# Transformer layer: rotary causal attention, eight routed experts, shared expert

A Trainium2 kernel in raw Bass, and a series of changes to it. Each change is traced through the code, then its result is given.

The kernel runs in phases, `project`, `attend`, `mix` and `experts`, each with one instruction stream per engine. `project` makes rotary queries and keys split into three bf16 parts, and `attend` walks 16 units (batch times head group) through a ring of three slots, with 12 score steps per unit. `mix` adds the attention output, normalises, routes each token and scatters its row to its expert's region, while a shared expert fills `acc`. `experts` works through 40 slots of 128 rows in two alternating buffer halves, then fetches the results back, adds `acc` and normalises. Counting semaphores order the engines, in steps of 1 for compute instructions and 16 for DMAs.

## The inputs

The reference program's inputs, by name, type and shape:

~~~text
L0_attn_x: float32 [4, 1024, 256]
L0_attn_Wq: float32 [256, 256]
L0_attn_Wk: float32 [256, 256]
L0_attn_Wv: float32 [256, 256]
L0_attn_Wo: float32 [256, 256]
L0_ffn_ln_w: float32 [256]
L0_ffn_ln_b: float32 [256]
L0_ffn_router_w: float32 [256, 8]
L0_ffn_gate_w: float32 [8, 256, 512]
L0_ffn_up_w: float32 [8, 256, 512]
L0_ffn_down_w: float32 [8, 512, 256]
L0_ffn_sh_gate: float32 [256, 512]
L0_ffn_sh_up: float32 [256, 512]
L0_ffn_sh_down: float32 [512, 256]
~~~

## The kernel

This version passes the check below. Parts that the changes do not touch are left out, as marked.

~~~python
from contextlib import ExitStack
import concourse.bass as bass
from concourse import mybir
import numpy as np
F32 = mybir.dt.float32
BF16 = mybir.dt.bfloat16
I32 = mybir.dt.int32
ALU = mybir.AluOpType
ACT = mybir.ActivationFunctionType
X = mybir.AxisListType.X
P = 128
BATCH, SEQ, D = 4, 1024, 256
HEADS = 16
DK = D // HEADS
TOKENS = BATCH * SEQ
DC = D // P
BLOCK = 512
BT = BLOCK // P
BLOCKS = TOKENS // BLOCK
TILES = TOKENS // P
SEQ_TILES = SEQ // P
GROUP = 4
GROUPS = HEADS // GROUP
UNITS = BATCH * GROUPS
GD = GROUP * DK
THETA = 10000.0
EPS = 1e-5
NEG = -3.0e38
PARTS = 3
K_PART = [0, 0, 1, 1, 0, 2]
Q_PART = [0, 1, 0, 1, 2, 0]
ROWS = DK * len(K_PART)
ROWS_MAX = ROWS + PARTS
EXPERTS = 8
INNER = 512
IC = INNER // P
REGION = TOKENS + P
SLOTS = TILES + EXPERTS
def wait(eng, semaphore, value):
    if not isinstance(value, int) or value > 0:
        eng.wait_ge(semaphore, value)
def stand(eng, marker):
    eng.sem_inc(marker, 1)
class Bufs:
    def __init__(self, nc, ctx):
        self.nc, self.ctx = nc, ctx
    def sb(self, name, shape, dtype=F32):
        return self.ctx.enter_context(self.nc.sbuf_tensor(name, shape, dtype))
    def ps(self, name, shape, dtype=F32):
        return self.ctx.enter_context(self.nc.psum_tensor(name, shape, dtype))
    def sem(self, name):
        return self.ctx.enter_context(self.nc.semaphore(name))
def project(nc, io, keep, scratch):
    ident = keep["ident"]
    v_all = keep["v_all"]
    ROPE_TILES = 2 * DC
    with ExitStack() as ctx:
# ... lines 58 to 81 left out
        v_kept = b.sem("v_kept")
        raw_ready, cos_ready = b.sem("raw_ready"), b.sem("cos_ready")
        swap_ready, sin_ready, rot_ready = b.sem("swap_ready"), b.sem("sin_ready"), b.sem("rot_ready")
        high_ready, rest_ready, mid_ready, low_ready = (
            b.sem("high_ready"), b.sem("rest_ready"), b.sem("mid_ready"), b.sem("low_ready"))
        stored = [b.sem(f"stored{q}") for q in range(ROPE_TILES)]
        dve_stood = b.sem("dve_stood")
        x_blocks = io["x"].rearrange("(n t p) d -> n p t d", t=BT, p=P)
        block = ctx.enter_context(nc.Block())
        @block.sync
        def _(sp):
            for n, name in enumerate(["Wq", "Wk", "Wv", "Wo"]):
                sp.dma_start(w_raw[:, n], io[name].rearrange("(c p) d -> p c d", p=P)).then_inc(w_in, 16)
            sp.dma_start(cos[:], io["cos"]).then_inc(tables_in, 16)
            sp.dma_start(sin[:], io["sin"]).then_inc(tables_in, 16)
            def load_x(i, odd):
                wait(sp, x_turned, i - 1)
# ... lines 99 to 109 left out
            def step(batch):
                load_x(2 * batch + 1, 1)
                store(2 * batch, 0, batch)
                if not (isinstance(batch, int) and batch == BATCH - 1):
                    load_x(2 * batch + 2, 0)
                store(2 * batch + 1, 1, batch)
# ... lines 116 to 162 left out
            def step(batch):
                project_qk(2 * batch, 0)
                turn_x(2 * batch + 1, 1, batch)
                project_v(2 * batch, 0)
                project_qk(2 * batch + 1, 1)
                if not (isinstance(batch, int) and batch == BATCH - 1):
                    turn_x(2 * batch + 2, 0, batch + 1)
                project_v(2 * batch + 1, 1)
# ... lines 171 to 175 left out
        def _(act):
            def copy_weight(n):
                act.wait_ge(w_turned, n + 1)
                dst = w_t[:, n] if n < 3 else keep["wo_t"][:]
                nc.scalar.activation(dst, turn_ps[:, n % 2].rearrange("p (c o) -> p c o", c=DC), ACT.Copy,
                                     scale=DK ** -0.5 if n == 0 else 1.0).then_inc(w_kept, 1)
            for n in range(4):
                copy_weight(n)
# ... lines 184 to 209 left out
            def step(batch):
                rope(2 * batch, 0, batch)
                copy_xt(2 * batch + 1, 1)
                keep_v(2 * batch, 0, batch)
                rope(2 * batch + 1, 1, batch)
                if not (isinstance(batch, int) and batch == BATCH - 1):
                    copy_xt(2 * batch + 2, 0)
                keep_v(2 * batch + 1, 1, batch)
# ... lines 218 to 222 left out
        def _(dve):
# ... lines 224 to 228 left out
            def rope(i, odd):
                for s in range(ROPE_TILES + 2):
                    if s < ROPE_TILES:
                        k = ROPE_TILES * i + s
                        dve.wait_ge(raw_ready, k + 1)
                        wait(dve, rot_ready, k - 1)
                        stand(dve, dve_stood)
                        nc.vector.stream_shuffle(swapped[:, s % 2], raw[:, s % 2], swap).then_inc(swap_ready, 1)
                        dve.wait_ge(swap_ready, k + 1)
                        nc.vector.tensor_tensor(swapped[:, s % 2], swapped[:, s % 2],
                                                sin[:, odd * BLOCK:(odd + 1) * BLOCK],
                                                ALU.mult).then_inc(sin_ready, 1)
                    if s >= 2:
                        q = s - 2
# ... lines 243 to 245 left out
                    if s < ROPE_TILES:
# ... lines 247 to 249 left out
                        nc.vector.tensor_tensor(rot[:, s % 2], cosed[:, s % 2], swapped[:, s % 2],
                                                ALU.add).then_inc(rot_ready, 1)
            dve.wait_ge(tables_in, 32)
            copy_xt(0, 0)
            def step(batch):
                rope(2 * batch, 0)
                copy_xt(2 * batch + 1, 1)
                rope(2 * batch + 1, 1)
                if not (isinstance(batch, int) and batch == BATCH - 1):
                    copy_xt(2 * batch + 2, 0)
# ... lines 260 to 264 left out
        def _(pool):
            nc.gpsimd.memset(ident[:], 0.0).then_inc(ident_half, 1)
            pool.wait_ge(ident_half, 1)
            nc.gpsimd.affine_select(out=ident[:], in_=ident[:], compare_op=ALU.not_equal, fill=1.0, base=0,
                                    pattern=[[-1, P]], channel_multiplier=1).then_inc(ident_made, 1)
            pool.wait_ge(tables_in, 32)
            def step(batch):
                for odd in range(2):
                    i = 2 * batch + odd
                    for s in range(ROPE_TILES + 1):
                        if s < ROPE_TILES:
                            k = ROPE_TILES * i + s
                            pool.wait_ge(raw_ready, k + 1)
                            wait(pool, rot_ready, k - 1)
                            nc.gpsimd.tensor_tensor(cosed[:, s % 2], raw[:, s % 2],
                                                    cos[:, odd * BLOCK:(odd + 1) * BLOCK],
                                                    ALU.mult).then_inc(cos_ready, 1)
                        if s >= 1:
                            q = s - 1
                            k = ROPE_TILES * i + q
                            pool.wait_ge(high_ready, k + 1)
                            wait(pool, low_ready, k - 1)
                            nc.gpsimd.tensor_tensor(rest[:, q % 2], rot[:, q % 2], parts[:, q, 0],
                                                    ALU.subtract).then_inc(rest_ready, 1)
            step(0)
            with pool.Fori(1, BATCH - 1) as batch:
                step(batch)
            step(BATCH - 1)
def rope_tables():
# ... lines 294 to 297 left out
    return np.tile(np.cos(angle), (P // DK, 1)), np.tile(np.sin(angle) * sign, (P // DK, 1))
class Unit:
    RING = 3
    def __init__(self, i, slot, turn):
        self.i, self.slot, self.turn = i, slot, turn
    def ahead(self, k):
        return Unit(self.i + k, (self.slot + k) % self.RING, self.turn + (self.slot + k) // self.RING)
    def exists(self):
        return not isinstance(self.i, int) or self.i < UNITS
    @staticmethod
    def number(i):
        return Unit(i, i % Unit.RING, i // Unit.RING)
def each_unit(eng, step):
    step(Unit.number(0))
    with eng.Fori(0, (UNITS - 1) // Unit.RING - 1) as turn:
        for k in range(1, 1 + Unit.RING):
            step(Unit(turn * Unit.RING + k, k % Unit.RING, turn + k // Unit.RING))
    for i in range(UNITS - Unit.RING, UNITS):
        step(Unit.number(i))
def attend_plan():
    order = [[0, 3, 2, 1], [0, 4, 5, 6, 7, 1, 2, 3]]
    steps = [(c, mt, max(mt - BT * c, 0) * P) for c in range(2) for mt in order[c]]
    pieces = []
    for t in range(SEQ_TILES):
        for chunk in range(t // BT + 1):
            keys = min((t + 1) * P - chunk * BLOCK, BLOCK)
            heads = {P: 4, 2 * P: 2}.get(keys, 1)
            pieces += [(h, heads, t, chunk, keys) for h in range(0, GROUP, heads)]
    rest, early = [4, 1, 2, 3, 4, 4, 3, 3], [2, 4, 4, 4]
    assert sum(rest) + sum(early) == len(pieces) and len(rest + early) == len(steps)
    return steps, pieces, rest, early
def attend(nc, io, keep, scratch):
    ident, v_all = keep["ident"], keep["v_all"]
    RING = Unit.RING
    steps, pieces, rest, early = attend_plan()
    STEPS, PIECES, EARLY = len(steps), len(pieces), sum(early)
    DIAGONAL = [s for s, (c, mt, _) in enumerate(steps) if mt >= BT * c]
    STACK_DMAS = 2 * len(K_PART)
    with ExitStack() as ctx:
        b = Bufs(nc, ctx)
        k_stack = b.sb("k_stack", [P, RING, GROUP, SEQ], BF16)
        q_stack = b.sb("q_stack", [P, RING, GROUP, SEQ], BF16)
        probs = b.sb("probs", [P, RING, GROUP, BLOCK])
        v_ones = b.sb("v_ones", [P, RING, SEQ_TILES, GROUP, 2 * DK])
        maxima = b.sb("maxima", [P, RING, 2, GROUP, SEQ_TILES])
        neg_max = b.sb("neg_max", [GROUP * SEQ_TILES, P])
        neg_rest = b.sb("neg_rest", [GROUP * SEQ_TILES, P])
# ... lines 345 to 353 left out
        turn_ps = b.ps("turn_ps2", [P, BT, P])
        loaded = [b.sem(f"stacks_loaded{r}") for r in range(RING)]
        neg_loaded = b.sem("neg_loaded")
        consts_half, consts_made, k_ones = b.sem("consts_half"), b.sem("consts_made"), b.sem("k_ones")
        piece_done, piece_reduced = b.sem("piece_done"), b.sem("piece_reduced")
        combined, max_turned = b.sem("combined"), b.sem("max_turned")
        neg_copied, neg_split = b.sem("neg_copied"), b.sem("neg_split")
        v_grouped = b.sem("v_grouped")
        scores_done, exp_done, masked = b.sem("scores_done"), b.sem("exp_done"), b.sem("masked")
        pv_done, out_copied = b.sem("pv_done"), b.sem("out_copied")
        out_turned, recip_done, normed = b.sem("out_turned"), b.sem("recip_done"), b.sem("normed")
        heads_stored = [b.sem("heads_stored0"), b.sem("heads_stored1")]
        pool_stood = b.sem("pool_stood")
        block = ctx.enter_context(nc.Block())
        @block.sync
        def _(sp):
            def load(u):
                if not u.exists():
                    return
                wait(sp, scores_done, 2 * STEPS * (u.i - 2))
                for stack, part, src in ((k_stack, K_PART, scratch["qk"][1]), (q_stack, Q_PART, scratch["qk"][0])):
                    for e, n in enumerate(part):
                        sp.dma_start(stack[e * DK:(e + 1) * DK, u.slot],
                                     src[u.i, n].rearrange("(h d) t -> d h t", d=DK)).then_inc(loaded[u.slot], 16)
            def send_neg(u):
                if not u.exists():
# ... lines 380 to 391 left out
            def step(u):
                load(u.ahead(2))
                store_heads(u.ahead(-1), 1)
                store_heads(u, 0)
                send_neg(u.ahead(1))
# ... lines 397 to 401 left out
            for c in range(2):
                sp.wait_ge(heads_stored[c], 16 * UNITS)
        @block.tensor
        def _(pe):
            def find_max(u, first, count):
                if not u.exists():
                    return
                for n in range(first, first + count):
                    h0, heads, t, chunk, keys = pieces[n]
                    if n == 0:
                        pe.wait_ge(loaded[u.slot], 16 * STACK_DMAS * (u.turn + 1))
                    wait(pe, piece_reduced, PIECES * u.i + n - 1)
                    for k in range(heads):
# ... lines 415 to 473 left out
            def step(u):
                begun = PIECES - sum(rest)
                for s in range(STEPS):
                    if s == 2:
                        turn_out(u.ahead(-1), 1)
                    if s == 6:
                        turn_out(u, 0)
                    if s == 9:
                        turn_max(u.ahead(1))
                    score(u, s)
                    if s < len(rest):
                        find_max(u.ahead(1), begun, rest[s])
                        begun += rest[s]
                    else:
                        n = s - len(rest)
                        find_max(u.ahead(2), sum(early[:n]), early[n])
                    times_v(u if s else u.ahead(-1), (s - 1) % STEPS)
# ... lines 491 to 499 left out
        def _(act):
            def exp(u, s):
                c, mt, n0 = steps[s]
                wait(act, pv_done, STEPS * u.i + s - 2)
                for pair in range(2):
                    act.wait_ge(scores_done, 2 * (STEPS * u.i + s) + pair + 1)
                    nc.scalar.activation(probs[:, s % RING, 2 * pair:2 * pair + 2, n0:],
                                         scores_ps[:, pair, :, n0:], ACT.Exp).then_inc(exp_done, 1)
            def copy_out(u, c):
                if isinstance(u.i, int) and u.i < 0:
                    return
                act.wait_ge(pv_done, STEPS * u.i + (BT if c == 0 else STEPS))
                wait(act, out_turned, 2 * u.i + c - 1)
                nc.scalar.copy(out_t[:, c], out_ps[:]).then_inc(out_copied, 1)
            def negate(u):
                if not u.exists():
                    return
                act.wait_ge(max_turned, u.i + 1)
                wait(act, neg_split, 4 * u.i)
                nc.scalar.mul(neg_max[:], turn_ps[:GROUP * SEQ_TILES, 0], -1.0).then_inc(neg_copied, 1)
            def step(u):
                for s in range(STEPS):
                    if s == 1:
                        copy_out(u.ahead(-1), 1)
                    if s == 5:
                        copy_out(u, 0)
                    if s == 9:
                        negate(u.ahead(1))
                    exp(u, s)
            for e in range(EXPERTS):
                for name in ("gate", "up"):
                    act.dma_start(keep[name][:, e], io[f"{name}_w"][e].rearrange("(c p) n -> p c n", p=P)).then_inc(
                        keep["weights_in"], 16)
            negate(Unit.number(0))
            each_unit(act, step)
            copy_out(Unit.number(UNITS - 1), 1)
        @block.vector
        def _(dve):
            def reduce(u, first, count):
                if not u.exists():
                    return
                for n in range(first, first + count):
                    h0, heads, t, chunk, keys = pieces[n]
# ... lines 543 to 554 left out
            def normalise(u, c):
# ... lines 556 to 560 left out
                rows = turn_ps[:].rearrange("p t (h e) -> p t h e", h=GROUP)
                nc.vector.reciprocal(recip[:, c], rows[:, :, :, DK]).then_inc(recip_done, 1)
                dve.wait_ge(recip_done, k + 1)
                nc.vector.tensor_tensor(heads_out[:, c], rows[:, :, :, :DK],
                                        recip[:, c].unsqueeze(3).to_broadcast([P, BT, GROUP, DK]),
                                        ALU.mult).then_inc(normed, 1)
            def step(u):
                begun = PIECES - sum(rest)
                for s in range(STEPS):
                    if s == 3:
                        normalise(u.ahead(-1), 1)
                    if s == 7:
                        normalise(u, 0)
                    if s == 8:
                        combine(u.ahead(1))
                    if s < len(rest):
                        reduce(u.ahead(1), begun, rest[s])
                        begun += rest[s]
                    else:
                        n = s - len(rest)
                        reduce(u.ahead(2), sum(early[:n]), early[n])
# ... lines 582 to 588 left out
        def _(pool):
# ... lines 590 to 593 left out
            nc.gpsimd.affine_select(out=mask[:], in_=mask[:], compare_op=ALU.is_ge, fill=NEG, base=0,
                                    pattern=[[-1, P]], channel_multiplier=1).then_inc(consts_made, 1)
            def group_v(u):
                if not u.exists():
                    return
                wait(pool, pv_done, STEPS * (u.i - 2))
                stand(pool, pool_stood)
                nc.gpsimd.tensor_copy(v_ones[:, u.slot, :, :, :DK],
                                      v_all[:, u.i].rearrange("p t (h d) -> p t h d", h=GROUP)).then_inc(v_grouped, 1)
            def split_neg(u):
                if not u.exists():
                    return
                n = 4 * u.i
                pool.wait_ge(neg_copied, u.i + 1)
                wait(pool, neg_loaded, 16 * PARTS * u.i)
                stand(pool, pool_stood)
                nc.gpsimd.tensor_copy(neg_parts[:, 0], neg_max[:]).then_inc(neg_split, 1)
                pool.wait_ge(neg_split, n + 1)
                nc.gpsimd.tensor_tensor(neg_rest[:], neg_max[:], neg_parts[:, 0], ALU.subtract).then_inc(neg_split, 1)
                pool.wait_ge(neg_split, n + 2)
                stand(pool, pool_stood)
                nc.gpsimd.tensor_copy(neg_parts[:, 1], neg_rest[:]).then_inc(neg_split, 1)
                pool.wait_ge(neg_split, n + 3)
                nc.gpsimd.tensor_tensor(neg_parts[:, 2], neg_rest[:], neg_parts[:, 1], ALU.subtract).then_inc(neg_split, 1)
            def drop_later_keys(u, s):
                c, mt, n0 = steps[s]
                pool.wait_ge(exp_done, 2 * (STEPS * u.i + s) + 2)
                stand(pool, pool_stood)
                tile = probs[:, s % RING, :, n0:n0 + P]
                nc.gpsimd.affine_select(out=tile, in_=tile, compare_op=ALU.is_ge, fill=0.0, base=0,
                                        pattern=[[0, GROUP], [1, P]], channel_multiplier=-1).then_inc(masked, 1)
            def step(u):
                for s in range(STEPS):
                    if s in DIAGONAL:
                        drop_later_keys(u, s)
                    if s == 8:
                        group_v(u.ahead(1))
                    if s == 9:
                        split_neg(u.ahead(1))
# ... lines 633 to 635 left out
            each_unit(pool, step)
def by_batch(eng, step):
    step(0)
    with eng.Fori(1, BATCH - 1) as batch:
        step(batch)
    step(BATCH - 1)
def mix(nc, io, keep, scratch):
    ident, wo_t, acc = keep["ident"], keep["wo_t"], keep["acc"]
    chosen_all, rank_all, counts = keep["chosen_all"], keep["rank_all"], keep["counts"]
    with ExitStack() as ctx:
# ... lines 646 to 700 left out
        gate_done, up_done, silu_made, hidden_made = (
            b.sem("gate_done"), b.sem("up_done"), b.sem("silu_made"), b.sem("hidden_made"))
        hidden_turned, hidden_t_kept, down_done, added = (
            b.sem("hidden_turned"), b.sem("hidden_t_kept"), b.sem("down_done"), b.sem("added"))
        block = ctx.enter_context(nc.Block())
        x_blocks = io["x"].rearrange("(n t p) d -> n p t d", t=BT, p=P)
        dve_stood, pool_stood = b.sem("dve_stood"), b.sem("pool_stood")
        VEC_STEPS = 16
        @block.sync
        def _(sp):
            def load(i, batch, odd):
                wait(sp, xf_made, i - 1)
                wait(sp, heads_turned, i - 1)
                sp.dma_start(res[:, odd], x_blocks[i]).then_inc(res_in[odd], 16)
                for g in range(GROUPS):
                    sp.dma_start(heads[:, odd, :, g], scratch["heads"][batch * GROUPS + g, odd].rearrange(
                        "p (t e) -> p t e", t=BT)).then_inc(heads_in[odd], 16)
            load(0, 0, 0)
            sp.dma_start(sh_gate[:], io["sh_gate"].rearrange("(c p) n -> p c n", p=P)).then_inc(ffn_in, 16)
            sp.dma_start(sh_up[:], io["sh_up"].rearrange("(c p) n -> p c n", p=P)).then_inc(ffn_in, 16)
            sp.dma_start(sh_down[:], io["sh_down"].rearrange("(c p) n -> p c n", p=P)).then_inc(ffn_in, 16)
            for e in range(EXPERTS):
                sp.dma_start(keep["down"][:, e], io["down_w"][e].rearrange("(c p) n -> p c n", p=P)).then_inc(
                    keep["down_in"], 16)
            def step(batch):
                load(2 * batch + 1, batch, 1)
                if not (isinstance(batch, int) and batch == BATCH - 1):
                    load(2 * batch + 2, batch + 1, 0)
            by_batch(sp, step)
        @block.tensor
        def _(pe):
# ... lines 732 to 763 left out
            def count_ranks(i, batch, odd):
# ... lines 765 to 770 left out
                last.then_inc(ranked, 1)
            def gate(i, t, odd):
                pe.wait_ge(xf_t_kept, i + 1)
                wait(pe, silu_made, BT * i + t - 1)
# ... lines 775 to 777 left out
                last.then_inc(gate_done, 1)
            def up(i, t, odd):
                wait(pe, hidden_made, BT * i + t - 1)
                for c in range(DC):
# ... lines 782 to 791 left out
            def down(i, t):
                pe.wait_ge(hidden_t_kept, BT * i + t + 1)
                wait(pe, added, BT * i + t)
                for c in range(IC):
                    last = nc.tensor.matmul(down_ps[:], hidden_t[:, t % 2, c * P:(c + 1) * P], sh_down[:, c],
# ... lines 797 to 802 left out
                def front(part):
                    if nxt is not None:
                        part(i + 1, nxt, 1 - odd)
# ... lines 806 to 826 left out
            def step(batch):
                block_step(2 * batch, 0, batch)
                last = isinstance(batch, int) and batch == BATCH - 1
                block_step(2 * batch + 1, 1, None if last else batch + 1)
# ... lines 831 to 836 left out
        def _(act):
            act.dma_start(router[:], io["router_w"].rearrange("(c p) n -> p c n", p=P)).then_inc(small_in, 16)
            act.dma_start(ln_w[:], io["ln_w"].partition_broadcast(P)).then_inc(small_in, 16)
            act.dma_start(ln_b[:], io["ln_b"].partition_broadcast(P)).then_inc(small_in, 16)
            def keep_heads(i, batch, odd):
                act.wait_ge(heads_turned, i + 1)
# ... lines 843 to 879 left out
            def step(batch):
                block_step(2 * batch, 0, batch)
                last = isinstance(batch, int) and batch == BATCH - 1
                block_step(2 * batch + 1, 1, None if last else batch + 1)
# ... lines 884 to 888 left out
        def _(dve):
# ... lines 890 to 892 left out
                instruction.then_inc(front_step, 1)
                dve.wait_ge(front_step, VEC_STEPS * i + state["n"])
            def take_moments(i, source):
                for t in range(BT):
                    last = nc.vector.bn_stats(stats[:, t], source[:, t])
                link(i, last)
                stand(dve, dve_stood)
                for t in range(BT):
                    last = nc.vector.bn_aggr(moments[:, t], stats[:, t])
                last.then_inc(moments_made, 1)
            def add_heads(i, batch, odd):
                state["n"] = 0
                dve.wait_ge(wo_done, i + 1)
                dve.wait_ge(res_in[odd], 16 * (batch + 1))
                link(i, nc.vector.tensor_tensor(
                    res[:, odd].rearrange("p t d -> p (t d)"), front_ps[:].rearrange("p c n -> p (c n)"),
                    res[:, odd].rearrange("p t d -> p (t d)"), ALU.add))
                wait(dve, rstd_made, 2 * i)
                take_moments(i, res[:, odd])
            def norm_first(i, batch, odd):
                dve.wait_ge(rstd_made, 2 * i + 1)
                wait(dve, added, BT * (i - 1))
                for t in range(BT):
                    last = nc.vector.tensor_scalar(x1[:, odd, t], res[:, odd, t], moments[:, t, 0:1],
# ... lines 917 to 930 left out
            def choose(i, batch, odd):
# ... lines 932 to 948 left out
                wait(dve, row_made, i)
                nc.vector.tensor_scalar(score[:, 1], score[:, 0], 0.5, 0.5, ALU.mult, ALU.add).then_inc(score_made, 1)
            def find_place(i, batch, odd):
                dve.wait_ge(ranked, i + 1)
# ... lines 953 to 965 left out
            def times_up(i, t):
                dve.wait_ge(silu_made, BT * i + t + 1)
                dve.wait_ge(up_done, BT * i + t + 1)
                wait(dve, hidden_turned, BT * i + t - 1)
                nc.vector.tensor_tensor(hidden[:, t % 2], silu[:, t % 2], up_ps[:, t % 2],
                                        ALU.mult).then_inc(hidden_made, 1)
            def add_shared(i, t, odd):
                dve.wait_ge(down_done, BT * i + t + 1)
                nc.vector.scalar_tensor_tensor(acc[:, BT * i + t], x1[:, odd, t], 2.0, down_ps[:],
                                               ALU.mult, ALU.add).then_inc(added, 1)
            def block_step(i, odd, nxt):
                def front(part):
                    if nxt is not None:
                        part(i + 1, nxt, 1 - odd)
                times_up(i, 0)
                times_up(i, 1)
# ... lines 982 to 992 left out
            def step(batch):
                block_step(2 * batch, 0, batch)
                last = isinstance(batch, int) and batch == BATCH - 1
                block_step(2 * batch + 1, 1, None if last else batch + 1)
# ... lines 997 to 1005 left out
        def _(pool):
# ... lines 1007 to 1011 left out
            pool.wait_ge(const_step, 4)
            nc.gpsimd.tensor_copy(number[:], number_i[:]).then_inc(const_step, 1)
            nc.gpsimd.affine_select(out=before[:], in_=before[:], compare_op=ALU.is_gt, fill=0.0, base=0,
                                    pattern=[[1, P]], channel_multiplier=-1).then_inc(const_step, 1)
            pool.wait_ge(const_step, 6)
            def make_rstd(i, which):
                k = 2 * i + which
                pool.wait_ge(moments_made, k + 1)
                stand(pool, pool_stood)
                nc.gpsimd.tensor_scalar(var_eps[:], moments[:, :, 1], EPS, None, ALU.add).then_inc(pool_step, 1)
                pool.wait_ge(pool_step, k + 1)
                nc.gpsimd.tensor_tensor(rstd[:], var_eps[:], minus_half[:], ALU.pow).then_inc(rstd_made, 1)
            def scatter(i, odd):
                pool.wait_ge(placed, i + 1)
                pool.wait_ge(row_made, i + 1)
                stand(pool, pool_stood)
                for t in range(BT):
                    nc.gpsimd.indirect_dma_start(
                        scratch["rows"], bass.IndirectOffsetOnAxis(place_i[:, odd, t:t + 1], 0),
                        row[:, t], None).then_inc(scattered, 16)
            def front(i, odd):
                make_rstd(i, 0)
                make_rstd(i, 1)
                scatter(i, odd)
            def step(batch):
                front(2 * batch + 1, 1)
                if not (isinstance(batch, int) and batch == BATCH - 1):
                    front(2 * batch + 2, 0)
            front(0, 0)
            by_batch(pool, step)
            pool.wait_ge(scattered, 16 * BT * BLOCKS)
def experts(nc, io, keep, scratch, out):
    ident, acc, gate_w, up_w, down_w = keep["ident"], keep["acc"], keep["gate"], keep["up"], keep["down"]
    chosen_all, rank_all, counts = keep["chosen_all"], keep["rank_all"], keep["counts"]
    IN = 3
    with ExitStack() as ctx:
        b = Bufs(nc, ctx)
        zeros = b.sb("zeros", [P, D])
        lane_i = b.sb("lane_i", [P, EXPERTS], I32)
        tail = b.sb("tail", [P, EXPERTS])
        tail_i = b.sb("tail_i", [P, EXPERTS], I32)
# ... lines 1053 to 1058 left out
        slot_i = b.sb("slot_i", [P, SLOTS], I32)
        slot = b.sb("slot", [P, SLOTS])
        begun = b.sb("begun", [P, SLOTS, EXPERTS])
        owner = b.sb("owner", [P, SLOTS])
        base = b.sb("base", [P, SLOTS])
        owner_i = b.sb("owner_i", [P, SLOTS], I32)
        source_i = b.sb("source_i", [P, SLOTS], I32)
        fetch = b.sb("fetch", [P, TILES])
        fetch_wide = b.sb("fetch_wide", [P, TILES, EXPERTS])
        fetch_i = b.sb("fetch_i", [P, 2, BT], I32)
        rows = b.sb("rows_in", [P, IN, D])
        rows_t = b.sb("rows_t", [P, 2, D])
        silu = b.sb("silu_e", [P, 2, INNER])
        hidden = b.sb("hidden_e", [P, 2, INNER])
        hidden_t = b.sb("hidden_t_e", [P, 2, INNER])
        result = b.sb("result", [P, 2, D])
        fetched = b.sb("fetched", [P, 2, BT, D])
# ... lines 1076 to 1088 left out
        tail_made = b.sem("tail_made")
        rows_in = [b.sem(f"rows_in{r}") for r in range(2)]
        rows_turned, rows_t_kept = b.sem("rows_turned"), b.sem("rows_t_kept")
        gate_done, up_done, silu_made, hidden_made = (
# ... lines 1093 to 1095 left out
        result_stored = [b.sem("result_stored0"), b.sem("result_stored1")]
        fetch_made, fetched_in = b.sem("fetch_made"), [b.sem("fetched_in0"), b.sem("fetched_in1")]
        summed, moments_made, pool_step, rstd_made, final_made = (
            b.sem("summed"), b.sem("moments_made_e"), b.sem("pool_step_e"), b.sem("rstd_made_e"), b.sem("final_made"))
        stats_made = b.sem("stats_made")
        out_stored = [b.sem("out_stored0"), b.sem("out_stored1")]
        dve_stood, pool_stood = b.sem("dve_stood"), b.sem("pool_stood")
        block = ctx.enter_context(nc.Block())
        out_blocks = out.rearrange("(n t p) d -> n p t d", t=BT, p=P)
        def by_pair(eng, step):
            step(0)
            with eng.Fori(1, SLOTS // 2 - 1) as pair:
                step(pair)
            step(SLOTS // 2 - 1)
        def inside(j):
            return not isinstance(j, int) or j < SLOTS
        @block.sync
        def _(sp):
            def load(j, odd, pair):
                if inside(j):
                    wait(sp, rows_turned, j - 1)
                    start = sp.value_load(source_i[0:1, bass.ds(j, 1)], min_val=0,
                                          max_val=EXPERTS * REGION - P)
                    sp.dma_start(rows[:, odd], scratch["rows"][bass.ds(start, P)]).then_inc(rows_in[odd], 16)
            def store(j, odd):
                sp.wait_ge(result_made, j + 1)
                sp.dma_start(scratch["results"][bass.ds(j * P, P)], result[:, odd]).then_inc(result_stored[odd], 16)
            sp.wait_ge(tails_set, 16 * EXPERTS)
            sp.wait_ge(tables_made, 1)
            load(0, 0, 0)
            load(1, 1, 0)
            def step(pair):
                load(2 * pair + 2, 0, pair + 1)
                store(2 * pair, 0)
                load(2 * pair + 3, 1, pair + 1)
                store(2 * pair + 1, 1)
            by_pair(sp, step)
            def store_out(batch):
                for odd in range(2):
                    i = 2 * batch + odd
                    sp.wait_ge(final_made, i + 1)
                    sp.dma_start(out_blocks[i], final[:, odd]).then_inc(out_stored[odd], 16)
            by_batch(sp, store_out)
            for odd in range(2):
                sp.wait_ge(out_stored[odd], 16 * BATCH)
        @block.tensor
        def _(pe):
            def turn_rows(j, odd, pair):
                if not inside(j):
                    return
                pe.wait_ge(rows_in[odd], 16 * (pair + 1))
                wait(pe, rows_t_kept, j)
                for c in range(DC):
# ... lines 1149 to 1176 left out
            def step(pair):
                for odd in range(2):
                    j = 2 * pair + odd
                    product(j + 1, 1 - odd, gate_w, gate_ps, silu_made, gate_done)
                    turn_hidden(j, odd)
                    product(j + 1, 1 - odd, up_w, up_ps, hidden_made, up_done)
                    down(j, odd)
                    turn_rows(j + 2, odd, pair + 1)
            pe.wait_ge(tables_made, 1)
            pe.wait_ge(keep["weights_in"], 16 * 2 * EXPERTS)
            pe.wait_ge(keep["down_in"], 16 * EXPERTS)
            turn_rows(0, 0, 0)
            turn_rows(1, 1, 0)
# ... lines 1190 to 1193 left out
        def _(act):
            def keep_rows(j, odd):
                if inside(j):
                    act.wait_ge(rows_turned, j + 1)
                    wait(act, up_done, j - 1)
                    nc.scalar.copy(rows_t[:, odd], rows_ps[:]).then_inc(rows_t_kept, 1)
            def make_silu(j, odd):
                if inside(j):
                    act.wait_ge(gate_done, j + 1)
                    wait(act, hidden_made, j - 1)
                    nc.scalar.activation(silu[:, odd], gate_ps[:, odd], ACT.Silu).then_inc(silu_made, 1)
            def keep_hidden(j, odd):
                act.wait_ge(hidden_turned, j + 1)
                wait(act, down_done, j - 1)
                nc.scalar.copy(hidden_t[:, odd], hidden_ps[:]).then_inc(hidden_t_kept, 1)
            def step(pair):
                for odd in range(2):
                    j = 2 * pair + odd
                    make_silu(j + 1, 1 - odd)
                    keep_hidden(j, odd)
                    keep_rows(j + 2, odd)
            keep_rows(0, 0)
            keep_rows(1, 1)
            make_silu(0, 0)
            by_pair(act, step)
        @block.vector
        def _(dve):
# ... lines 1221 to 1256 left out
            def times_up(j, odd):
                if inside(j):
# ... lines 1259 to 1261 left out
                    nc.vector.tensor_tensor(hidden[:, odd], silu[:, odd], up_ps[:, odd],
                                            ALU.mult).then_inc(hidden_made, 1)
            def keep_result(j, odd, pair):
                dve.wait_ge(down_done, j + 1)
                wait(dve, result_stored[odd], 16 * pair)
                nc.vector.tensor_copy(result[:, odd], down_ps[:]).then_inc(result_made, 1)
            def step(pair):
                for odd in range(2):
                    j = 2 * pair + odd
                    times_up(j + 1, 1 - odd)
                    keep_result(j, odd, pair)
            times_up(0, 0)
            by_pair(dve, step)
            def finish(batch):
                for odd in range(2):
                    i = 2 * batch + odd
                    if not (isinstance(batch, int) and batch == BATCH - 1 and odd):
                        wait(dve, fetched_in[1 - odd], 16 * BT * (batch + odd))
                        nc.vector.tensor_copy(fetch_i[:, 1 - odd],
                                              fetch[:, bass.ds(BT * i + BT, BT)]).then_inc(fetch_made, 1)
                    dve.wait_ge(fetched_in[odd], 16 * BT * (batch + 1))
                    flat = "p t d -> p (t d)"
                    nc.vector.tensor_tensor(fetched[:, odd].rearrange(flat), fetched[:, odd].rearrange(flat),
                                            acc[:, bass.ds(BT * i, BT)].rearrange(flat), ALU.add).then_inc(summed, 1)
                    dve.wait_ge(summed, i + 1)
                    for t in range(BT):
                        last = nc.vector.bn_stats(stats[:, t], fetched[:, odd, t])
                    last.then_inc(stats_made, 1)
                    dve.wait_ge(stats_made, i + 1)
                    stand(dve, dve_stood)
                    for t in range(BT):
                        last = nc.vector.bn_aggr(moments[:, t], stats[:, t])
                    last.then_inc(moments_made, 1)
                    dve.wait_ge(rstd_made, i + 1)
                    wait(dve, out_stored[odd], 16 * batch)
                    for t in range(BT):
                        last = nc.vector.tensor_scalar(final[:, odd, t], fetched[:, odd, t], moments[:, t, 0:1],
                                                       rstd[:, t:t + 1], ALU.subtract, ALU.mult)
                    last.then_inc(final_made, 1)
            nc.vector.tensor_copy(fetch_i[:, 0], fetch[:, 0:BT]).then_inc(fetch_made, 1)
            by_batch(dve, finish)
        @block.gpsimd
        def _(pool):
            nc.gpsimd.memset(zeros[:], 0.0).then_inc(pool_const, 1)
            nc.gpsimd.memset(ones_e[:], 1.0).then_inc(pool_const, 1)
            nc.gpsimd.iota(lane_i[:], pattern=[[REGION, EXPERTS]], base=0, channel_multiplier=1).then_inc(pool_const, 1)
            nc.gpsimd.iota(slot_i[:], pattern=[[1, SLOTS]], base=0, channel_multiplier=0).then_inc(pool_const, 1)
            nc.gpsimd.memset(minus_half[:], -0.5).then_inc(pool_const, 1)
            pool.wait_ge(pool_const, 5)
            pool.wait_ge(tail_made, 1)
            for e in range(EXPERTS):
                nc.gpsimd.indirect_dma_start(scratch["rows"], bass.IndirectOffsetOnAxis(tail_i[:, e:e + 1], 0),
                                             zeros[:], None).then_inc(tails_set, 16)
            for odd in range(2):
                pool.wait_ge(result_stored[odd], 16 * (SLOTS // 2))
            def fetch_block(i, odd):
                pool.wait_ge(fetch_made, i + 1)
                wait(pool, final_made, i - 1)
                stand(pool, pool_stood)
                for t in range(BT):
                    nc.gpsimd.indirect_dma_start(
                        fetched[:, odd, t], None, scratch["results"],
                        bass.IndirectOffsetOnAxis(fetch_i[:, odd, t:t + 1], 0)).then_inc(fetched_in[odd], 16)
            def make_rstd(i):
                pool.wait_ge(moments_made, i + 1)
                stand(pool, pool_stood)
                nc.gpsimd.tensor_scalar(var_eps[:], moments[:, :, 1], EPS, None, ALU.add).then_inc(pool_step, 1)
                pool.wait_ge(pool_step, i + 1)
                nc.gpsimd.tensor_tensor(rstd[:], var_eps[:], minus_half[:], ALU.pow).then_inc(rstd_made, 1)
            fetch_block(0, 0)
            def step(batch):
                fetch_block(2 * batch + 1, 1)
                make_rstd(2 * batch)
                if not (isinstance(batch, int) and batch == BATCH - 1):
                    fetch_block(2 * batch + 2, 0)
                make_rstd(2 * batch + 1)
            by_batch(pool, step)
def layer(nc, io, out):
    scratch = {
        "qk": [nc.dram_tensor(f"{n}_parts", [UNITS, PARTS, GD, SEQ], BF16).ap() for n in "qk"],
        "heads": nc.dram_tensor("heads_rows", [UNITS, 2, P, BT * GD], F32).ap(),
        "rows": nc.dram_tensor("expert_rows", [EXPERTS * REGION, D], F32).ap(),
        "results": nc.dram_tensor("expert_results", [SLOTS * P, D], F32).ap(),
# ... lines 1345 to 1366 left out
_INPUTS = {
# ... lines 1368 to 1372 left out
def kernel(**inputs):
# ... lines 1374 to 1380 left out
    io = {name: nc.dram_tensor(f"in_{name}", a.shape, mybir.dt.from_np(a.dtype), kind="ExternalInput").ap()
          for name, a in arrays.items()}
    out = nc.dram_tensor("out", [TOKENS, D], F32, kind="ExternalOutput").ap()
# ... lines 1384 to 1387 left out
~~~

## The check

Each version is built for the chip and then run in the instruction-level simulator with its race detector on. The run must end, and the outputs must be finite and agree with the reference within bounds. A version can fail by a data race (a PSUM bank conflict among them), a semaphore race, a deadlock, NaN or inf, wrong values, a read of memory that it has not written, or a refusal by the build. The simulator fills memory that was never written with NaN and refuses most reads of bytes that still belong to an earlier tile.

## Change 1, to the kernel above

This one passes the check and is taken as given; a later change starts from it.

~~~diff
--- before.py
+++ after.py
@@ -85,7 +85,7 @@
         high_ready, rest_ready, mid_ready, low_ready = (
             b.sem("high_ready"), b.sem("rest_ready"), b.sem("mid_ready"), b.sem("low_ready"))
         stored = [b.sem(f"stored{q}") for q in range(ROPE_TILES)]
-        dve_stood = b.sem("dve_stood")
+        v_set = b.sem("v_set")
         x_blocks = io["x"].rearrange("(n t p) d -> n p t d", t=BT, p=P)
         block = ctx.enter_context(nc.Block())
         @block.sync
@@ -232,7 +232,6 @@
                         k = ROPE_TILES * i + s
                         dve.wait_ge(raw_ready, k + 1)
                         wait(dve, rot_ready, k - 1)
-                        stand(dve, dve_stood)
                         nc.vector.stream_shuffle(swapped[:, s % 2], raw[:, s % 2], swap).then_inc(swap_ready, 1)
                         dve.wait_ge(swap_ready, k + 1)
                         nc.vector.tensor_tensor(swapped[:, s % 2], swapped[:, s % 2],
@@ -363,7 +362,6 @@
         pv_done, out_copied = b.sem("pv_done"), b.sem("out_copied")
         out_turned, recip_done, normed = b.sem("out_turned"), b.sem("recip_done"), b.sem("normed")
         heads_stored = [b.sem("heads_stored0"), b.sem("heads_stored1")]
-        pool_stood = b.sem("pool_stood")
         block = ctx.enter_context(nc.Block())
         @block.sync
         def _(sp):
@@ -597,7 +595,6 @@
                 if not u.exists():
                     return
                 wait(pool, pv_done, STEPS * (u.i - 2))
-                stand(pool, pool_stood)
                 nc.gpsimd.tensor_copy(v_ones[:, u.slot, :, :, :DK],
                                       v_all[:, u.i].rearrange("p t (h d) -> p t h d", h=GROUP)).then_inc(v_grouped, 1)
             def split_neg(u):
@@ -606,19 +603,16 @@
                 n = 4 * u.i
                 pool.wait_ge(neg_copied, u.i + 1)
                 wait(pool, neg_loaded, 16 * PARTS * u.i)
-                stand(pool, pool_stood)
                 nc.gpsimd.tensor_copy(neg_parts[:, 0], neg_max[:]).then_inc(neg_split, 1)
                 pool.wait_ge(neg_split, n + 1)
                 nc.gpsimd.tensor_tensor(neg_rest[:], neg_max[:], neg_parts[:, 0], ALU.subtract).then_inc(neg_split, 1)
                 pool.wait_ge(neg_split, n + 2)
-                stand(pool, pool_stood)
                 nc.gpsimd.tensor_copy(neg_parts[:, 1], neg_rest[:]).then_inc(neg_split, 1)
                 pool.wait_ge(neg_split, n + 3)
                 nc.gpsimd.tensor_tensor(neg_parts[:, 2], neg_rest[:], neg_parts[:, 1], ALU.subtract).then_inc(neg_split, 1)
             def drop_later_keys(u, s):
                 c, mt, n0 = steps[s]
                 pool.wait_ge(exp_done, 2 * (STEPS * u.i + s) + 2)
-                stand(pool, pool_stood)
                 tile = probs[:, s % RING, :, n0:n0 + P]
                 nc.gpsimd.affine_select(out=tile, in_=tile, compare_op=ALU.is_ge, fill=0.0, base=0,
                                         pattern=[[0, GROUP], [1, P]], channel_multiplier=-1).then_inc(masked, 1)
@@ -704,7 +698,6 @@
             b.sem("hidden_turned"), b.sem("hidden_t_kept"), b.sem("down_done"), b.sem("added"))
         block = ctx.enter_context(nc.Block())
         x_blocks = io["x"].rearrange("(n t p) d -> n p t d", t=BT, p=P)
-        dve_stood, pool_stood = b.sem("dve_stood"), b.sem("pool_stood")
         VEC_STEPS = 16
         @block.sync
         def _(sp):
@@ -896,7 +889,6 @@
                 for t in range(BT):
                     last = nc.vector.bn_stats(stats[:, t], source[:, t])
                 link(i, last)
-                stand(dve, dve_stood)
                 for t in range(BT):
                     last = nc.vector.bn_aggr(moments[:, t], stats[:, t])
                 last.then_inc(moments_made, 1)
@@ -1017,14 +1009,12 @@
             def make_rstd(i, which):
                 k = 2 * i + which
                 pool.wait_ge(moments_made, k + 1)
-                stand(pool, pool_stood)
                 nc.gpsimd.tensor_scalar(var_eps[:], moments[:, :, 1], EPS, None, ALU.add).then_inc(pool_step, 1)
                 pool.wait_ge(pool_step, k + 1)
                 nc.gpsimd.tensor_tensor(rstd[:], var_eps[:], minus_half[:], ALU.pow).then_inc(rstd_made, 1)
             def scatter(i, odd):
                 pool.wait_ge(placed, i + 1)
                 pool.wait_ge(row_made, i + 1)
-                stand(pool, pool_stood)
                 for t in range(BT):
                     nc.gpsimd.indirect_dma_start(
                         scratch["rows"], bass.IndirectOffsetOnAxis(place_i[:, odd, t:t + 1], 0),
@@ -1099,7 +1089,6 @@
             b.sem("summed"), b.sem("moments_made_e"), b.sem("pool_step_e"), b.sem("rstd_made_e"), b.sem("final_made"))
         stats_made = b.sem("stats_made")
         out_stored = [b.sem("out_stored0"), b.sem("out_stored1")]
-        dve_stood, pool_stood = b.sem("dve_stood"), b.sem("pool_stood")
         block = ctx.enter_context(nc.Block())
         out_blocks = out.rearrange("(n t p) d -> n p t d", t=BT, p=P)
         def by_pair(eng, step):
@@ -1288,7 +1277,6 @@
                         last = nc.vector.bn_stats(stats[:, t], fetched[:, odd, t])
                     last.then_inc(stats_made, 1)
                     dve.wait_ge(stats_made, i + 1)
-                    stand(dve, dve_stood)
                     for t in range(BT):
                         last = nc.vector.bn_aggr(moments[:, t], stats[:, t])
                     last.then_inc(moments_made, 1)
@@ -1317,14 +1305,12 @@
             def fetch_block(i, odd):
                 pool.wait_ge(fetch_made, i + 1)
                 wait(pool, final_made, i - 1)
-                stand(pool, pool_stood)
                 for t in range(BT):
                     nc.gpsimd.indirect_dma_start(
                         fetched[:, odd, t], None, scratch["results"],
                         bass.IndirectOffsetOnAxis(fetch_i[:, odd, t:t + 1], 0)).then_inc(fetched_in[odd], 16)
             def make_rstd(i):
                 pool.wait_ge(moments_made, i + 1)
-                stand(pool, pool_stood)
                 nc.gpsimd.tensor_scalar(var_eps[:], moments[:, :, 1], EPS, None, ALU.add).then_inc(pool_step, 1)
                 pool.wait_ge(pool_step, i + 1)
                 nc.gpsimd.tensor_tensor(rstd[:], var_eps[:], minus_half[:], ALU.pow).then_inc(rstd_made, 1)
~~~

## Change 2, on top of change 1

~~~diff
--- before.py
+++ after.py
@@ -85,7 +85,7 @@
         high_ready, rest_ready, mid_ready, low_ready = (
             b.sem("high_ready"), b.sem("rest_ready"), b.sem("mid_ready"), b.sem("low_ready"))
         stored = [b.sem(f"stored{q}") for q in range(ROPE_TILES)]
-        v_set = b.sem("v_set")
+        dve_stood = b.sem("dve_stood")
         x_blocks = io["x"].rearrange("(n t p) d -> n p t d", t=BT, p=P)
         block = ctx.enter_context(nc.Block())
         @block.sync
@@ -232,6 +232,7 @@
                         k = ROPE_TILES * i + s
                         dve.wait_ge(raw_ready, k + 1)
                         wait(dve, rot_ready, k - 1)
+                        stand(dve, dve_stood)
                         nc.vector.stream_shuffle(swapped[:, s % 2], raw[:, s % 2], swap).then_inc(swap_ready, 1)
                         dve.wait_ge(swap_ready, k + 1)
                         nc.vector.tensor_tensor(swapped[:, s % 2], swapped[:, s % 2],
@@ -963,8 +964,7 @@
                                         ALU.mult).then_inc(hidden_made, 1)
             def add_shared(i, t, odd):
                 dve.wait_ge(down_done, BT * i + t + 1)
-                nc.vector.scalar_tensor_tensor(acc[:, BT * i + t], x1[:, odd, t], 2.0, down_ps[:],
-                                               ALU.mult, ALU.add).then_inc(added, 1)
+                nc.vector.tensor_tensor(acc[:, BT * i + t], down_ps[:], x1[:, odd, t], ALU.add).then_inc(added, 1)
             def block_step(i, odd, nxt):
                 def front(part):
                     if nxt is not None:
~~~

The change renames `v_set` to `dve_stood`, puts the `stand` call back in `project`'s `rope`, and makes `add_shared` a plain `tensor_tensor` add of `down_ps` and `x1`. Two things are to be checked: whether `acc` receives `x1` with the weight that the reference gives it, and whether `dve_stood` is declared in `project` and `stand` still defined where `rope` calls it.

In the kernel above, which agrees with the reference, `acc` receives `x1` times 2.0 plus `down_ps`. The new `tensor_tensor` writes `down_ps` plus `x1`, so every element of `acc` loses one `x1`. `finish` sums `fetched` and `acc`, subtracts the mean and multiplies by `rstd`. Call the shared and routed expert output r. The sum was 2·x1 + r and is now x1 + r. Apart from the small EPS, the normalisation divides out a common factor, so the new row equals the normalised 2·x1 + 2r: the experts count twice against the residual. `fetched` still comes from `scratch["results"]`, and it does not carry the missing `x1`.

`project` declares `dve_stood`, and `stand` is still defined in the version it starts from, so `rope` resolves both names. The call raises the marker 4 × 8 = 32 times and holds nothing. `added` still rises once per tile behind `down_done`, so the engines proceed as before. The run ends, and `out` holds rows with the residual at half its weight.

Verdict: it gives wrong values.

Result: the version gave wrong values.

~~~text
output 0 (4, 1024, 256): relative error 2.719e-02 (under 2e-2 is asked for); farthest at (0, 606, 75): -1.4332143068313599 for -1.1545957326889038
~~~

## Change 3, to the kernel above

~~~diff
--- before.py
+++ after.py
@@ -308,11 +308,12 @@
     def number(i):
         return Unit(i, i % Unit.RING, i // Unit.RING)
 def each_unit(eng, step):
-    step(Unit.number(0))
-    with eng.Fori(0, (UNITS - 1) // Unit.RING - 1) as turn:
-        for k in range(1, 1 + Unit.RING):
+    for i in range(2):
+        step(Unit.number(i))
+    with eng.Fori(0, (UNITS - 4) // Unit.RING) as turn:
+        for k in range(2, 2 + Unit.RING):
             step(Unit(turn * Unit.RING + k, k % Unit.RING, turn + k // Unit.RING))
-    for i in range(UNITS - Unit.RING, UNITS):
+    for i in range(UNITS - 2, UNITS):
         step(Unit.number(i))
 def attend_plan():
     order = [[0, 3, 2, 1], [0, 4, 5, 6, 7, 1, 2, 3]]
@@ -333,6 +334,7 @@
     STEPS, PIECES, EARLY = len(steps), len(pieces), sum(early)
     DIAGONAL = [s for s, (c, mt, _) in enumerate(steps) if mt >= BT * c]
     STACK_DMAS = 2 * len(K_PART)
+    PER_TURN = EXPERTS // ((UNITS - 4) // RING)
     with ExitStack() as ctx:
         b = Bufs(nc, ctx)
         k_stack = b.sb("k_stack", [P, RING, GROUP, SEQ], BF16)
@@ -517,19 +519,25 @@
                 act.wait_ge(max_turned, u.i + 1)
                 wait(act, neg_split, 4 * u.i)
                 nc.scalar.mul(neg_max[:], turn_ps[:GROUP * SEQ_TILES, 0], -1.0).then_inc(neg_copied, 1)
+            def load_weights(u):
+                if isinstance(u.i, int) or u.slot == 1:
+                    return
+                name, turn = ("gate", u.turn) if u.slot == 2 else ("up", u.turn - 1)
+                for k in range(PER_TURN):
+                    e = PER_TURN * turn + k
+                    act.dma_start(keep[name][:, bass.ds(e, 1)], io[f"{name}_w"][bass.ds(e, 1)].rearrange(
+                        "e (c p) n -> p e c n", p=P)).then_inc(keep["weights_in"], 16)
             def step(u):
                 for s in range(STEPS):
                     if s == 1:
                         copy_out(u.ahead(-1), 1)
                     if s == 5:
                         copy_out(u, 0)
+                    if s == 8:
+                        load_weights(u)
                     if s == 9:
                         negate(u.ahead(1))
                     exp(u, s)
-            for e in range(EXPERTS):
-                for name in ("gate", "up"):
-                    act.dma_start(keep[name][:, e], io[f"{name}_w"][e].rearrange("(c p) n -> p c n", p=P)).then_inc(
-                        keep["weights_in"], 16)
             negate(Unit.number(0))
             each_unit(act, step)
             copy_out(Unit.number(UNITS - 1), 1)
@@ -1043,7 +1051,6 @@
 def experts(nc, io, keep, scratch, out):
     ident, acc, gate_w, up_w, down_w = keep["ident"], keep["acc"], keep["gate"], keep["up"], keep["down"]
     chosen_all, rank_all, counts = keep["chosen_all"], keep["rank_all"], keep["counts"]
-    IN = 3
     with ExitStack() as ctx:
         b = Bufs(nc, ctx)
         zeros = b.sb("zeros", [P, D])
@@ -1066,7 +1073,7 @@
         fetch = b.sb("fetch", [P, TILES])
         fetch_wide = b.sb("fetch_wide", [P, TILES, EXPERTS])
         fetch_i = b.sb("fetch_i", [P, 2, BT], I32)
-        rows = b.sb("rows_in", [P, IN, D])
+        rows = b.sb("rows_in", [P, 2, D])
         rows_t = b.sb("rows_t", [P, 2, D])
         silu = b.sb("silu_e", [P, 2, INNER])
         hidden = b.sb("hidden_e", [P, 2, INNER])
~~~

The change peels two units at each end of `each_unit`, moves the `gate` and `up` loads into `load_weights` inside the loop, and gives `rows` two buffers. Two things are to be checked: whether `load_weights` loads every expert once, so that `weights_in` reaches `16 * 2 * EXPERTS`, and whether `each_unit` visits every unit once with its own `slot` and `turn`.

UNITS is 16, so the loop makes (16 − 4) // 3 = 4 trips and PER_TURN is 8 // 4 = 2. `load_weights` returns for an integer `u.i` and for slot 1. At k = 2 the slot is 2 and `u.turn` equals the trip, so `gate` gets experts 2·turn and 2·turn + 1. At k = 3 the slot is 0 and `u.turn - 1` is the trip again, so `up` gets the same two. Trips 0 to 3 cover experts 0 to 7 once per name: 16 DMAs of 16, the 256 of `16 * 2 * EXPERTS`. The wait asks for the full sum, so all have landed.

`each_unit` runs units 0 and 1, then `turn * 3 + k` for k = 2, 3, 4, which is 2 to 13, then 14 and 15. The slots 2, 0, 1 and turns turn, turn + 1, turn + 1 equal i % 3 and i // 3. Each unit runs once. In the loop `exists` is always true; the furthest look ahead printed, `ahead(2)` from unit 13, is unit 15, which does exist.

`rows` is indexed by `odd`, 0 or 1, and `load` waits for `rows_turned` at j − 1, past tile j − 2 of that half. Two buffers hold.

Verdict: it passes the check.

Result: the version passed the check.

## Change 4, to the kernel above

~~~diff
--- before.py
+++ after.py
@@ -308,11 +308,12 @@
     def number(i):
         return Unit(i, i % Unit.RING, i // Unit.RING)
 def each_unit(eng, step):
-    step(Unit.number(0))
-    with eng.Fori(0, (UNITS - 1) // Unit.RING - 1) as turn:
-        for k in range(1, 1 + Unit.RING):
+    for i in range(2):
+        step(Unit.number(i))
+    with eng.Fori(0, (UNITS - 4) // Unit.RING) as turn:
+        for k in range(2, 2 + Unit.RING):
             step(Unit(turn * Unit.RING + k, k % Unit.RING, turn + k // Unit.RING))
-    for i in range(UNITS - Unit.RING, UNITS):
+    for i in range(UNITS - 2, UNITS):
         step(Unit.number(i))
 def attend_plan():
     order = [[0, 3, 2, 1], [0, 4, 5, 6, 7, 1, 2, 3]]
@@ -526,11 +527,11 @@
                     if s == 9:
                         negate(u.ahead(1))
                     exp(u, s)
+            negate(Unit.number(0))
             for e in range(EXPERTS):
                 for name in ("gate", "up"):
                     act.dma_start(keep[name][:, e], io[f"{name}_w"][e].rearrange("(c p) n -> p c n", p=P)).then_inc(
                         keep["weights_in"], 16)
-            negate(Unit.number(0))
             each_unit(act, step)
             copy_out(Unit.number(UNITS - 1), 1)
         @block.vector
@@ -1066,7 +1067,7 @@
         fetch = b.sb("fetch", [P, TILES])
         fetch_wide = b.sb("fetch_wide", [P, TILES, EXPERTS])
         fetch_i = b.sb("fetch_i", [P, 2, BT], I32)
-        rows = b.sb("rows_in", [P, IN, D])
+        rows = b.sb("rows_in", [P, 2, D])
         rows_t = b.sb("rows_t", [P, 2, D])
         silu = b.sb("silu_e", [P, 2, INNER])
         hidden = b.sb("hidden_e", [P, 2, INNER])
~~~

The change peels two units at each end of `each_unit`, issues `negate(Unit.number(0))` before the `gate` and `up` loads, and gives `rows` two buffers. Two things are to be checked: whether `each_unit` visits every unit once with its own `slot` and `turn`, and whether the wait on `max_turned` in `negate` can be met without any load queued behind it.

UNITS is 16 and RING is 3. `each_unit` runs units 0 and 1, then (16 − 4) // 3 = 4 trips of k = 2, 3, 4, which is units 2 to 13, then 14 and 15. In the loop the slots are 2, 0, 1 and the turns turn, turn + 1, turn + 1, which are i % 3 and i // 3 for i = 3·turn + k. `Unit.number` gives the same for the peeled four. Each unit runs once with its own slot and turn. In the loop `exists` is always true; the furthest look ahead printed, `ahead(2)` from unit 13, is unit 15, which does exist.

For unit 0 `negate` waits for `max_turned` at 1, and `wait(act, neg_split, 0)` emits nothing. The 16 loads now behind it write `keep["gate"]` and `keep["up"]` and add to `weights_in`, whose 256 the tensor engine awaits in `experts`. The maxima start from `find_max`, which waits for 16 × 12 = 192 on `loaded[0]`, supplied by the sync engine's stack DMAs. So unit 0's maxima need none of these loads.

`rows` is indexed by `odd`, 0 or 1, and `load` waits for `rows_turned` at j − 1, past the earlier tile of that half. Two buffers suffice.

Verdict: it passes the check.

Result: the version passed the check.

## Change 5, on top of change 4

This one passes the check and is taken as given; a later change starts from it.

~~~diff
--- before.py
+++ after.py
@@ -1044,7 +1044,6 @@
 def experts(nc, io, keep, scratch, out):
     ident, acc, gate_w, up_w, down_w = keep["ident"], keep["acc"], keep["gate"], keep["up"], keep["down"]
     chosen_all, rank_all, counts = keep["chosen_all"], keep["rank_all"], keep["counts"]
-    IN = 3
     with ExitStack() as ctx:
         b = Bufs(nc, ctx)
         zeros = b.sb("zeros", [P, D])
~~~

## Change 6, on top of change 5

~~~diff
--- before.py
+++ after.py
@@ -527,7 +527,6 @@
                     if s == 9:
                         negate(u.ahead(1))
                     exp(u, s)
-            negate(Unit.number(0))
             for e in range(EXPERTS):
                 for name in ("gate", "up"):
                     act.dma_start(keep[name][:, e], io[f"{name}_w"][e].rearrange("(c p) n -> p c n", p=P)).then_inc(
~~~

The change removes the call `negate(Unit.number(0))` that the Activation engine makes before the weight loads and `each_unit`. Two things are to be checked: whether `neg_copied` reaches `u.i + 1` for each unit that `split_neg` waits on, and whether `neg_max` holds the first unit's negated maxima when `split_neg` reads it.

The Activation engine raises `neg_copied` in `negate`, by 1 per call. With the early call gone the calls left are `negate(u.ahead(1))` at `s == 9`, for units 1 to 15: fifteen increments, where `split_neg` asks for u.i + 1, so 1 for unit 0 and 16 for unit 15. The first increment must come from unit 1's `negate` in unit 0's step, and that call has `wait(act, neg_split, 4 * u.i)`, a wait for 4, ahead of its `mul`. Those four are unit 0's four Pool instructions in `split_neg`, which stand behind `pool.wait_ge(neg_copied, u.i + 1)`, a wait for 1. So `neg_copied` needs `neg_split` and `neg_split` needs `neg_copied`, both at 0. The circle is closed. Activation parks even before that call: `exp` passes no bias, so the negated maxima have to enter the scores; unit 0's parts are never made or sent, and its first `exp` waits for `scores_done`.

`neg_max` is written by the `nc.scalar.mul` in `negate`, and its first content would now be unit 1's maxima. That is a second fault, but Pool's wait stands ahead of the read, so the engines park before `split_neg` reads anything.

Verdict: it deadlocks.

Result: the version deadlocked.

~~~text
DeadlockException: Deadlock detected!
simulate(): machine quiescent with 58 timeline(s) still parked — deadlock:
  core 0 I-1338: parked on SemWait { wait: SyncWait { sync_type: semaphore, id: 142, ant_name: Some("neg_split"), wait_mode: sem_ge_imm, wait_value: Some(4), wait_reg: None }, receive_overhead_ns: 0 }
  core 0 I-1748: parked on DeviceAcquire { device: Engine { engine: PE, component: WAIT_STAGE }, role: OTHER, parts: DeviceParts { mask: 65535, mode: 0 } }
  core 0 I-1748: parked on SemWait { wait: SyncWait { sync_type: semaphore, id: 133, ant_name: Some("neg_loaded"), wait_mode: sem_ge_imm, wait_value: Some(48), wait_reg: None }, receive_overhead_ns: 29 }
  core 0 I-1749: parked on DeviceAcquire { device: Engine { engine: PE, component: WAIT_STAGE }, role: OTHER, parts: DeviceParts { mask: 65535, mode: 0 } }
[cut]
~~~

## Change 7, to the kernel above

~~~diff
--- before.py
+++ after.py
@@ -530,7 +530,6 @@
                 for name in ("gate", "up"):
                     act.dma_start(keep[name][:, e], io[f"{name}_w"][e].rearrange("(c p) n -> p c n", p=P)).then_inc(
                         keep["weights_in"], 16)
-            negate(Unit.number(0))
             each_unit(act, step)
             copy_out(Unit.number(UNITS - 1), 1)
         @block.vector
~~~

The change removes the call `negate(Unit.number(0))` that stands between the weight loads and `each_unit` on the Activation engine. Two things are to be checked: whether `neg_max` is written with the first unit's negated maxima before `split_neg` reads it, and whether `neg_copied` reaches every count that its waiters require.

`neg_max` is written by `nc.scalar.mul(neg_max[:], ...)` in `negate`. Without the call ahead of `each_unit`, the first writer is `negate(u.ahead(1))` at `s == 9` of unit 0, which carries unit 1's maxima. Unit 0's maxima never reach the buffer. `split_neg` does not read it early, since `pool.wait_ge(neg_copied, u.i + 1)` holds unit 0 until the count is 1.

That count comes from `negate`, one per call. The 16 steps make calls for units 1 to 15, so `neg_copied` could reach 15 against the 16 that unit 15 asks for; the stop comes much sooner. Unit 1's call runs `wait(act, neg_split, 4 * u.i)` before its `mul`, a wait for 4. The four increments of `neg_split` are unit 0's four instructions in `split_neg`, all behind `neg_copied` at 1. So Activation needs `neg_split` from Pool, Pool needs `neg_copied` from Activation, and both stand at 0. The `exp` calls of steps 0 to 8, ahead of this call, raise only `exp_done`. Unit 0's parts are never made or sent. `exp` passes no bias, so these parts have to enter the scores; Activation already parks in its first `exp`, which waits for `scores_done`, and the attention phase stops.

Verdict: it deadlocks.

Result: the version deadlocked.

~~~text
DeadlockException: Deadlock detected!
simulate(): machine quiescent with 58 timeline(s) still parked — deadlock:
  core 0 I-1338: parked on SemWait { wait: SyncWait { sync_type: semaphore, id: 142, ant_name: Some("neg_split"), wait_mode: sem_ge_imm, wait_value: Some(4), wait_reg: None }, receive_overhead_ns: 0 }
  core 0 I-1746: parked on DeviceAcquire { device: Engine { engine: PE, component: WAIT_STAGE }, role: OTHER, parts: DeviceParts { mask: 65535, mode: 0 } }
  core 0 I-1746: parked on SemWait { wait: SyncWait { sync_type: semaphore, id: 133, ant_name: Some("neg_loaded"), wait_mode: sem_ge_imm, wait_value: Some(48), wait_reg: None }, receive_overhead_ns: 29 }
  core 0 I-1747: parked on DeviceAcquire { device: Engine { engine: PE, component: WAIT_STAGE }, role: OTHER, parts: DeviceParts { mask: 65535, mode: 0 } }
[cut]
~~~
